# A change to a kernel

A Trainium2 kernel in raw Bass. Each change is traced through the code before it is run; then its result is given, and at the end why.

## The inputs

From the reference program:

~~~python
kernel_name = 'mk_xattn_ffn_d2_seqx_r8_fd5d6e'
~~~

The reference program's inputs, by name, type and shape:

~~~text
x: float32 [64, 64, 128]
ctx_1024: float32 [64, 64, 128]
mask_BxS2_fk1: float32 [64, 64]
mask_BxS2_if1: int32 [64, 64]
L0_xattn_Wq: float32 [128, 1024]
L0_xattn_Wkv: float32 [128, 2048]
L0_xattn_Wo: float32 [1024, 128]
L0_xattn_bo: float32 [128]
L0_ffn_gate_w: float32 [8, 128]
L0_ffn_W1: float32 [8, 192, 128]
L0_ffn_W2: float32 [8, 128, 96]
L0_ffn_Ws1: float32 [384, 128]
L0_ffn_Ws2: float32 [128, 192]
L1_xattn_Wq: float32 [128, 128]
L1_xattn_Wk: float32 [128, 128]
L1_xattn_Wv: float32 [128, 128]
L1_xattn_Wo: float32 [128, 128]
L1_xattn_bo: float32 [128]
L1_ffn_Wg: float32 [8, 128]
L1_ffn_W1: float32 [8, 341, 128]
L1_ffn_W2: float32 [8, 341, 128]
L1_ffn_W3: float32 [8, 128, 341]
~~~

## The kernel

This version passes the check below. Parts that the changes do not touch are left out, as marked.

~~~python
from contextlib import ExitStack
import numpy as np
import concourse.bass as bass
from concourse import mybir
F32 = mybir.dt.float32
F32R = mybir.dt.float32r
I32 = mybir.dt.int32
U32 = mybir.dt.uint32
ALU = mybir.AluOpType
ACT = mybir.ActivationFunctionType
AX_X = mybir.AxisListType.X
P = 128
B, S, D = 64, 64, 128
TOK = B * S
TILES = TOK // P
GROUPS = TILES // 2
GT = 2 * P
GB = GT // S
HEADS = 16
HP = HEADS // 2
# ... lines 21 to 23 left out
E = 8
# ... lines 25 to 34 left out
ROW = D + 2
# ... lines 36 to 42 left out
class Step:
    def __init__(self, first, reg=None, per=0):
        self.first, self.reg, self.per = first, reg, per
    def times(self, m, add=0):
        c = self.first * m + add
        return c if self.reg is None or not self.per * m else self.reg * (self.per * m) + c
    def plus(self, n):
        return Step(self.first + n, self.reg, self.per)
    def halved(self, add=0):
        c = (self.first + add) // 2
        return c if self.reg is None else self.reg * (self.per // 2) + c
    @property
    def parity(self):
        return self.first % 2
class Turn(Step):
    def __init__(self, first, reg, per, banks):
        Step.__init__(self, first, reg, per)
        self.banks = banks
        self.bank = first % banks
    def earlier(self, add=0):
        c = self.first // self.banks + add
        return c if self.reg is None else self.reg * (self.per // self.banks) + c
class Slots:
    def __init__(self, base, sizes, has, first_body, last_body, banks):
        self.sizes, self.has, self.banks, self.before = sizes, has, banks, {}
# ... lines 68 to 81 left out
def has_attn(g, part):
    return {"ln": 0 <= g + 2 < GROUPS, "X": 0 <= g + 1 < GROUPS, "QKa": 0 <= g + 1 < GROUPS,
            "QKb": 0 <= g + 1 < GROUPS, "Va": 0 <= g + 1 < GROUPS, "Vb": 0 <= g + 1 < GROUPS, "S": 0 <= g < GROUPS, "PTodd": 1 <= g <= GROUPS,
            "Wo": 1 <= g <= GROUPS, "tail": 1 <= g <= GROUPS, "PTeven": 0 <= g < GROUPS}[part]
# ... lines 86 to 88 left out
def has_route(g, part):
    gates, ranks, places = 0 <= g - 2 < GROUPS, 0 <= g - 3 < GROUPS, 0 <= g - 4 < GROUPS
    return {"gates": gates, "ranks": ranks, "places": places, "Xr": gates, "LR": gates or ranks}[part]
def has_attn_route(g, part):
    return has_route(g, part) if part in ("Xr", "LR") else has_attn(g, part)
def has_expert(j, part):
    return {"X": 0 <= j + 1 < NT, "U": 0 <= j < NT, "H": 0 <= j - 1 < NT, "O": 0 <= j - 2 < NT,
# ... lines 96 to 108 stand in the diff
                       LAST_BODY[_ph], RING[_ph % 2]))
EXPERT = Slots(SLOTS[1].end, [("X", 1), ("H", 1)], has_expert, -1, NT + 2, RING[1])
TILE_FIRST, TILE_UNROLL = 5, 8
# ... lines 112 to 124 stand in the diff
        v = load(tile, n) if load else None
        return lambda t: v[t.first - tile.first]
    def straight(bodies, lo, n):
        v = values(Step(lo), n)
        for j in bodies:
            body(Step(j), v)
# ... lines 131 to 139 left out
def build(nc, x, ctxT, maskT, mask_rows, imask_rows, wa, woa, boa, wfa, wfo,
          wbg, wob, bob, wfb, wfbo, cosT, sinT, hm, vm, cz, rc, rows_d, y_d, out, upto=4):
    phases = range(min(upto, 3))
    with ExitStack() as ctx:
        def sb(name, shape, dt=F32):
            return ctx.enter_context(nc.sbuf_tensor(name, shape, dt))
        def ps(name, shape):
            return ctx.enter_context(nc.psum_tensor(name, shape, F32))
        def sem(name):
            return ctx.enter_context(nc.semaphore(name))
        xs = sb("xs", [P, TILES, D])
        ident = sb("ident", [P, P])
# ... lines 152 to 181 left out
        kT = sb("kT", [P, 2, HP, GT])
# ... lines 183 to 204 left out
        ex2 = sb("ex2", [P, 2, 2])
        hot = sb("hot", [P, 2, 2, E])
        both = sb("both", [P, 2, E])
        cum = sb("cum", [P, 2, 2, E])
# ... lines 209 to 215 stand in the diff
        ntile = sb("ntile", [P, E])
        cume = sb("cume", [P, E])
        last = sb("last", [P, 1])
        idb = sb("idb", [P, 4], I32)
# ... lines 220 to 226 left out
        qr = v[:, 1, 1, 0:GT]
        oT1 = v[:, 1, 1, GT:2 * GT]
        hbuf = sm[:].rearrange("p a h q -> p (a h q)")[:, 0:4 * CH0].rearrange("p (n c) -> p n c", n=4)
        flat = pT[:].rearrange("p a h q -> p (a h q)")
        th = flat[:, 0:2 * CH0].rearrange("p (n c) -> p n c", n=2)
# ... lines 232 to 241 stand in the diff
        yl = [t[:].rearrange("p a h t -> p (a h t)").rearrange("p (n c) -> p n c", n=TILES) for t in (qT, kT)]
        hT = qT[:, 0].rearrange("p h t -> p (h t)")[:, 0:1024].rearrange("p (n c) -> p n c", n=2)
        (rc_number, rc_first, rc_pad, rc_padnum, rc_edge, rc_upto, rc_tile, rc_unused, rc_before, rc_ones) = (
            rcs[:, a:a + n] for a, n in zip(RC_AT, RC_SIZES))
        banks = ps("banks", [P, 8, 512])
        ST = banks[:, 0:4, :]
# ... lines 248 to 298 left out
        s.dve_waited = sem("dve_waited")
# ... lines 300 to 307 left out
        s.pads_zero = sem("pads_zero")
        s.r_bn_done = sem("r_bn_done")
# ... lines 310 to 317 left out
        s.route_step = sem("route_step")
# ... lines 319 to 326 stand in the diff
        s.pads_stored = sem("pads_stored")
# ... lines 328 to 342 left out
        def full(k):
            return ring_full[k.banks][k.bank]
        def free(k):
            return ring_free[k.banks][k.bank]
        w_landed = [s.w_landed0, s.w_landed1]
# ... lines 348 to 354 stand in the diff
        wchunks.append(wchunk(woa, big_h, big_l, 3072, 1024))
# ... lines 356 to 366 left out
        def turn_of(ph, g, part, n=0):
            return SLOTS[ph].turn(g, part, n)
# ... lines 369 to 374 left out
        def _(sp):
            def load_w(c):
                if c >= 2:
                    sp.wait_ge(s.w_split, c - 1)
                src, _, _, n = wchunks[c]
                sp.dma_start(wst[:, c % 2, 0:n], src).then_inc(w_landed[c % 2], 16)
            def loads(ph, g):
# ... lines 382 to 384 left out
                if g.first >= 0 or ph:
                    sp.wait_ge(s.cl_ready, g.times(1, a + 1))
                    sp.wait_ge(s.bias_ready, g.times(1, a + 1))
                sp.dma_start(cst[:, p, :], ctxT[:, bass.ds(g.times(GT, 2 * GT), GT)]).then_inc(ctx_in[p], 16)
                rows = mask_rows if ph == 0 else imask_rows
# ... lines 390 to 393 left out
            sp.dma_start(xs[:, 0:4, :], xd[:, 0:4, :]).then_inc(s.x_first, 16)
# ... lines 395 to 399 left out
            for dst, src in ((bo[0][:], boa), (bo[1][:], bob), (qmask[0:S, :], maskT), (qmask[S:P, :], maskT)):
                sp.dma_start(dst, src).then_inc(s.misc_in, 16)
            loads(0, Step(-1))
            sp.dma_start(xs[:, 4:TILES, :], xd[:, 4:TILES, :]).then_inc(s.x_rest, 16)
            load_w(4)
            load_w(5)
            for dst, src in ((ropec[:], cosT), (ropes[:], sinT), (headmask[:], hm), (causal[:], cz), (vmask[:], vm),
                             (wob_sb[:], wob), (w2a[:], wfo), (w2b[:], wfbo), (rcs[:], rc)):
                sp.dma_start(dst, src).then_inc(s.later_in, 16)
# ... lines 409 to 411 left out
            if upto > 2:
# ... lines 413 to 420 left out
                run_bodies(sp, 1, lambda g: loads(2, g), 2)
            sp.wait_ge(s.pads_ready, 1)
            _, behind = nc.values_load_multi_w_load_instructions(
                padi[0:1, 0:E], engines=[mybir.EngineType.SP], min_val=0, max_val=E * REG - P,
                skip_runtime_bounds_check_because="a place behind an expert's tokens")
# ... lines 426 to 433 stand in the diff
                    return
                if j.first >= 4:
                    sp.wait_ge(s.e_numbered, j.times(1, -3))
                sp.dma_start(xt[:, j.first % 4, :], rows_d[bass.ds(base(j), P), :]).then_inc(row_in[j.first % 4], 16)
# ... lines 438 to 443 left out
            for i in range(4):
                sp.wait_ge(e_stored[i], 16 * len(range(i, NT, 4)))
# ... lines 446 to 452 left out
            for c in range(4):
                sp.wait_ge(s.added, 2 * (c + 1))
                sp.dma_start(od[:, c * part:(c + 1) * part, :], xs[:, c * part:(c + 1) * part, :]).then_inc(s.stored, 16)
            sp.wait_ge(s.stored, 64)
        @block.gpsimd
        def _(pool):
            nc.gpsimd.memset(ident[:], 0.0).then_inc(s.fixed, 1)
# ... lines 460 to 467 left out
            def rstd_of(ph, g):
                n = ph * GROUPS + 2
                pool.wait_ge(s.ln_stats, g.times(1, n + 1))
                pool.sem_inc(s.pool_waited, 1)
# ... lines 472 to 484 left out
            def attn_body(ph, g):
# ... lines 486 to 493 stand in the diff
                    rstd_r_of(g)
                if has_attn(f, "S"):
                    centre(g.times(2, n), 0)
                if has_attn(f, "X") and ph == 2:
                    for u, dst in enumerate((qr, kT[:, (f + 1) % 2, 0, :])):
                        k = qk_turn(ph, g, u)
                        pool.wait_ge(free(k), k.earlier(1))
                        nc.gpsimd.tensor_tensor(dst, rope_t[:, 2 * u, :], rope_t[:, 2 * u + 1, :],
# ... lines 502 to 507 stand in the diff
                nc.gpsimd.indirect_dma_start(rows_d, bass.IndirectOffsetOnAxis(ap=index, axis=0), row, None
                                             ).then_inc(done, 16)
            def rstd_r_of(g):
                pool.wait_ge(s.r_stats, g.times(1, -1))
                pool.sem_inc(s.pool_waited, 1)
                nc.gpsimd.tensor_scalar(var_r[:, :], mv_r[:, :, 1], EPS, None, ALU.add).then_inc(s.r_var, 1)
                pool.wait_ge(s.r_var, g.times(1, -1))
# ... lines 515 to 527 stand in the diff
                    pool.wait_ge(s.e_copied, j.times(1, -2))
                    pool.sem_inc(s.pool_waited, 1)
# ... lines 530 to 538 left out
        def _(act):
            def take(k):
                act.wait_ge(full(k), k.earlier(1))
                return ST[:, k.bank, :]
            def copy(o, i):
                return nc.scalar.activation(o, i, ACT.Copy)
            def split_high(c):
                _, h, _, n = wchunks[c]
                act.wait_ge(w_landed[c % 2], 16 * (c // 2 + 1))
                copy(h, wst[:, c % 2, 0:n]).then_inc(s.w_high, 1)
            def x_high(ph, g):
                k = turn_of(ph, g, "X")
                copy(xh[:, (g.first + 1) % 2, :], take(k)[:, 0:GT]).then_inc(s.xh_ready, 1)
# ... lines 552 to 554 left out
            def probs_turned(ph, g, part, p):
                for u in range(2):
                    k = turn_of(ph, g, part, u)
                    copy(pT[:, p, 4 * u:4 * u + 4, :], take(k).rearrange("p (h q) -> p h q", h=4)
                         ).then_inc(free(k), 1)
# ... lines 560 to 567 left out
            def queries(g, pairs):
                for u in pairs:
                    k = qk_turn(0, g, 2 * u)
                    copy(qT[:, (g.first + 1) % 2, 2 * u:2 * u + 2, :], take(k).rearrange("p (h t) -> p h t", h=2)
                         ).then_inc(free(k), 1)
            def values(g, t):
                k = v_turn(0, g, 2 * t)
                copy(v[:, (g.first + 1) % 2, t, 0:512], take(k)).then_inc(free(k), 1)
            def attn_body(ph, g):
# ... lines 577 to 579 left out
                if has_attn(f, "X"):
                    b = (f + 1) % 2
                    x_high(ph, g)
                    act.wait_ge(ctx_in[b], g.plus(1).halved(a) * 16 + 16)
                    copy(ch[:, b, :], cst[:, b, :]).then_inc(s.ch_ready, 1)
# ... lines 585 to 591 left out
                    out_high(ph, g.times(2, n - 1), 1)
                if has_attn(f, "S"):
# ... lines 594 to 601 stand in the diff
                    k = turn_of(ph, g, "Wo")
                    nc.scalar.activation(yT[:, :], take(k)[:, 0:GT], ACT.Identity, bias=bo[ph // 2][:, 0:1]
                                         ).then_inc(free(k), 1)
                if has_attn(f, "Vb") and ph == 0:
                    values(g, 1)
# ... lines 607 to 615 stand in the diff
                f, lay = g.first, ph // 2
                cn, w, bl, bn = CHN0, CH0, BL0, BN0
                nj, m0 = 2 * cn, 0
                if has_ffn(f, "X"):
                    x_high(ph, g)
                    if f < 0:
                        logits_out(ST[:, turn_of(ph, g, "L").bank, :], g.times(1, 2))
                        gate_exp(g, 1)
                for j in range(nj):
# ... lines 625 to 630 left out
                    if has_ffn(f, "Tp" if j == 0 else "T0"):
# ... lines 632 to 635 left out
                        copy(hT[0:bl, (j + 1) % 2, 0:bn * P], i[0:bl, 0:bn * P]).then_inc(free(turned), 1)
                    if j == 0 and has_ffn(f, "X") and f >= 0:
                        logits_out(ST[:, turn_of(ph, g, "L").bank, :], g.times(1, 2))
                    if j == 3 and has_ffn(f, "X") and f >= 0:
                        gate_exp(g, 1)
            def route_high(g):
# ... lines 642 to 648 stand in the diff
            def expert_body(j, _):
                f = j.first
                if has_expert(f, "X"):
                    copy(xh[:, (f + 1) % 2, 0:P], take(EXPERT.turn(j, "X"))[:, 0:P]).then_inc(s.row_high, 1)
# ... lines 653 to 656 left out
                if has_expert(f, "H"):
# ... lines 658 to 660 left out
                    copy(hT[0:BL1, (f - 1) % 2, 0:BN1 * P], take(k)[0:BL1, 0:BN1 * P]).then_inc(free(k), 1)
            def logits_out(o, ready):
                act.wait_ge(s.lgt_ready, ready)
                copy(lgt[:, :], o[0:E, GT:2 * GT]).then_inc(s.lgt_copied, 1)
# ... lines 665 to 674 left out
        def _(dve):
            V = nc.vector
            def take(k):
                dve.wait_ge(full(k), k.earlier(1))
# ... lines 679 to 683 left out
            def ln_stats(ph, g):
                f, n = g.first, ph * GROUPS + 2
                if f == -2:
                    if ph == 0:
                        dve.wait_ge(s.x_first, 16)
                    elif ph % 2:
                        last = turn_of(ph - 1, Step(GROUPS), "tail", 2 - (ph + 1) // 2)
                        dve.wait_ge(free(last), last.earlier(1))
# ... lines 692 to 773 left out
            def values(g, t):
                k = v_turn(0, g, 2 * t + 1)
                V.tensor_copy(v[:, (g.first + 1) % 2, t, 512:1024], take(k)).then_inc(free(k), 1)
            def place_values(g):
# ... lines 778 to 783 left out
                ins.then_inc(free(k), 1)
# ... lines 785 to 789 left out
            def attn_body(ph, g):
                f, n, a = g.first, ph // 2 * TILES, ph // 2 * GROUPS
# ... lines 792 to 806 stand in the diff
                    route_stats(g)
                if has_attn(f, "S"):
                    mask_and_max(ph, g.times(2, n), g, 0)
                if has_attn(f, "X"):
                    if ph == 0:
                        for u in range(4):
                            k = qk_turn(0, g, 2 * u + 1)
                            V.tensor_copy(kT[:, b, 2 * u:2 * u + 2, :], take(k).rearrange("p (h t) -> p h t", h=2)
                                          ).then_inc(free(k), 1)
                    else:
                        if f >= 0:
                            dve.wait_ge(s.rope_done, g.times(2, 2))
                        for u in range(2):
                            k = qk_turn(ph, g, u)
                            i = take(k)
                            for r, tab in enumerate((ropec, ropes)):
                                ins = V.tensor_tensor(
                                    rope_t[:, 2 * u + r, :].rearrange("p (b k) -> p b k", b=GB),
                                    i[:, r * GT:(r + 1) * GT].rearrange("p (b k) -> p b k", b=GB),
# ... lines 826 to 831 stand in the diff
                    out_low(ph, g.times(2, n - 1), 1)
                if ph and has_route(f, "ranks"):
# ... lines 834 to 852 left out
                if has_attn(f, "tail"):
                    for u in range((2, 1)[ph // 2]):
# ... lines 855 to 857 left out
                        V.tensor_tensor(xg, take(k)[:, 0:n_t * D].rearrange("p (t d) -> p t d", t=n_t), xg, ALU.add
                                        ).then_inc(free(k), 1)
# ... lines 860 to 863 left out
            def gate_logits(ph, g):
                k = turn_of(ph, g, "L")
                V.tensor_copy(lg[:], take(k)[:, 0:2 * E].rearrange("p (t e) -> p t e", t=2)
                              ).then_inc(free(k), 1)
            def gate_top(ph, g):
                k = turn_of(ph, g, "L")
                dve.wait_ge(free(k), k.earlier(1))
                dve.sem_inc(s.dve_waited, 1)
# ... lines 872 to 902 left out
            def ffn_body(ph, g):
# ... lines 904 to 915 left out
                for j in range(nj):
# ... lines 917 to 919 left out
                    if has_ffn(f, "T0"):
                        m = g.times(nj, m0 + j)
                        gate, y, u, h = GY[:, j % 2, 0:w], GY[:, j % 2, 512:512 + w], ub[:, j % 2, 0:w], hbuf[:, j % 4, 0:w]
                        if j == 0:
                            dve.wait_ge(s.w_ready, g.times(1, lay * GROUPS + 1))
# ... lines 925 to 951 left out
            def route_link(counter, steps, g, ahead, before=0):
                done = [before]
                def step(ins):
                    done[0] += 1
                    ins.then_inc(counter, 1)
# ... lines 957 to 962 stand in the diff
                dve.wait_ge(s.r_bn_done, g.times(2, -2))
                dve.sem_inc(s.dve_waited, 1)
                V.bn_aggr(mv_r[:, 0, :], stats_r[:, 0, :])
                V.bn_aggr(mv_r[:, 1, :], stats_r[:, 1, :]).then_inc(s.r_stats, 1)
            def route_norm(g):
# ... lines 968 to 977 stand in the diff
            def route_low(g):
                k = turn_of(2, g, "Xr")
                b = g.parity
                dve.wait_ge(s.r_xh_ready, g.times(1, -1))
                V.tensor_tensor(xl[:, b, :], take(k)[:, 0:GT], xh[:, b, :].bitcast(F32), ALU.subtract).then_inc(free(k), 1)
            def route_take(g):
                k = turn_of(2, g.plus(-1), "LR")
                i = take(k)
                if has_route(g.first - 1, "gates"):
                    ins = V.tensor_copy(lg[:], i[:, 0:2 * E].rearrange("p (t e) -> p t e", t=2))
                if has_route(g.first - 1, "ranks"):
                    ins = V.tensor_tensor(rankb[:], i[:, 2 * E:4 * E].rearrange("p (t e) -> p t e", t=2),
                                          rc_first.unsqueeze(1).broadcast_to([P, 2, E]), ALU.add)
                ins.then_inc(free(k), 1)
            def route_places(g):
                k = turn_of(2, g.plus(-1), "LR")
                dve.wait_ge(free(k), k.earlier(1))
# ... lines 995 to 1001 stand in the diff
                dve.wait_ge(free(k), k.earlier(1))
                b = 1 - g.parity
                step, done = route_link(s.route_step, ROUTE_STEPS, g, -3)
                dve.sem_inc(s.dve_waited, 1)
# ... lines 1006 to 1015 left out
                                     topf[:, :, 0:2].unsqueeze(3).broadcast_to([P, 2, 2, E]), ALU.is_equal))
# ... lines 1017 to 1032 stand in the diff
                done = [0]
                def step(ins):
# ... lines 1035 to 1040 stand in the diff
                V.tensor_copy(padi[:], padf[:]).then_inc(s.pads_ready, 1)
                c = cmp[:, 0:E * TILES].rearrange("p (e n) -> p e n", e=E)
# ... lines 1043 to 1065 left out
            def expert_body(j, _):
# ... lines 1067 to 1071 left out
                if has_expert(f, "X"):
                    k = EXPERT.turn(j, "X")
                    dve.wait_ge(s.row_high, j.times(1, 2))
                    V.tensor_tensor(xl[:, (f + 1) % 2, 0:P], take(k)[:, 0:P], xh[:, (f + 1) % 2, 0:P].bitcast(F32),
                                    ALU.subtract).then_inc(free(k), 1)
                if has_expert(f, "H"):
                    i = f - 1
                    if i >= 4:
                        dve.wait_ge(e_stored[i % 4], Turn(i, j.reg, j.per, 4).earlier() * 16)
# ... lines 1081 to 1100 left out
            dve.sem_inc(s.x_added, 1)
# ... lines 1102 to 1104 left out
            dve.wait_ge(s.misc_in, MISC)
            for ph in phases:
# ... lines 1107 to 1116 stand in the diff
            add_places()
        @block.tensor
        def _(pe):
            T = nc.tensor
            def bank(k):
                if k.reg is not None or k.first >= k.banks:
                    pe.wait_ge(free(k), k.earlier())
                return ST[:, k.bank, :]
            def taken(k):
                pe.wait_ge(free(k), k.earlier(1))
            def waited():
                pe.sem_inc(s.pe_waited, 1)
# ... lines 1129 to 1132 left out
            def turn_x(ph, g):
                k = turn_of(ph, g, "X")
                o = bank(k)
                pe.wait_ge(s.xn_ready, g.times(1, ph * GROUPS + 2))
                for t in range(2):
                    ins = T.transpose(o[:, t * P:(t + 1) * P], xn[:, t, :], ident[:, :])
                ins.then_inc(full(k), 1)
            def project_qk(ph, g, turns):
                b = (g.first + 1) % 2
                for u in turns:
# ... lines 1143 to 1146 left out
                    if u == 1:
                        pe.wait_ge(s.cl_ready, g.times(1, ph // 2 * GROUPS + 2))
# ... lines 1149 to 1156 left out
                    ins.then_inc(full(k), 1)
# ... lines 1158 to 1206 left out
            def weight_values(ph, g, part, grp, t):
                lay = ph // 2
                tile = grp.times(2, lay * TILES + t)
                b = grp.parity
                for u in range(2):
                    taken(turn_of(ph, g, part, u))
                if ph == 0:
                    if not (grp.first == 0 and grp.reg is None and t == 0):
                        pe.wait_ge(s.ol_ready, tile)
                    waited()
                    for hp in range(HP):
                        for h2 in range(2):
                            for c in range(2):
                                h = 2 * hp + h2
                                ins = T.matmul(AO[h2 * 64:h2 * 64 + 64, c, hp * S:(hp + 1) * S],
                                               v[c * S:c * S + S, b, t, h * 64:(h + 1) * 64],
                                               pT[c * S:c * S + S, t, hp, h2 * 64:h2 * 64 + 64], start=True, stop=True)
                else:
                    pe.wait_ge(s.oh_ready, tile)
                    waited()
                    for j in range(4):
                        for r in range(4):
                            for c in range(2):
                                h = 4 * r + j
                                ins = T.matmul(AO[32 * r:32 * r + 32, c, 0:S],
                                               v[c * S:c * S + S, b, 0, t * 512 + j * D + 32 * r:t * 512 + j * D + 32 * r + 32],
                                               pT[c * S:c * S + S, t, h // 2, h % 2 * 64:h % 2 * 64 + 64],
                                               start=(j == 0), stop=(j == 3))
                ins.then_inc(s.attn_out, 1)
            def project_out(ph, g):
# ... lines 1237 to 1248 left out
                ins.then_inc(full(k), 1)
            def turn_back(ph, g):
                taken(turn_of(ph, g, "Wo"))
                for t in range(2):
# ... lines 1253 to 1256 left out
                    ins = T.transpose(o[:, a:a + P], yT[:, t * P:(t + 1) * P], ident[:, :])
                    if ph == 0 or t == 1:
                        ins.then_inc(full(k), 1)
            def turn_rows(g):
                k = turn_of(2, g, "Xr")
# ... lines 1262 to 1268 stand in the diff
                k = turn_of(2, g, "LR")
                o = bank(k)
                if has_route(f, "ranks"):
                    pe.wait_ge(s.choices, g.times(1, -2))
                    T.matmul(o[:, 2 * E:4 * E], rc_before, both[:].rearrange("p t e -> p (t e)"), start=True, stop=False)
                    ins = T.matmul(o[:, 2 * E:4 * E], rc_ones, cum[:, 1 - b].rearrange("p t e -> p (t e)"),
                                   start=False, stop=True)
                if has_route(f, "gates"):
                    taken(turn_of(2, g, "Xr"))
                    logits_turned(o, b, 5 * D + E)
                else:
                    ins.then_inc(full(k), 1)
            def attn_body(ph, g):
# ... lines 1282 to 1287 stand in the diff
                    project_qk(ph, g, range((6, 2)[ph // 2]))
                if has_attn(f, "PTodd"):
                    turn_probs(ph, g, "PTodd", g.plus(-1), 1)
# ... lines 1291 to 1294 left out
                if has_attn(f, "PTodd"):
# ... lines 1296 to 1303 stand in the diff
                    project_out(ph, g)
                if has_attn(f, "Vb") and ph == 0:
# ... lines 1306 to 1320 stand in the diff
            def logits_back(o, copied):
                pe.wait_ge(s.lgt_copied, copied)
                waited()
                for t in range(2):
                    ins = T.transpose(o[:, t * E:(t + 1) * E], lgt[:, t * P:(t + 1) * P], ident[0:E, 0:E])
                return ins
            def ffn_body(ph, g):
# ... lines 1328 to 1334 left out
                if kl and f < 0:
# ... lines 1336 to 1338 left out
                    logits_back(gate_bank, g.times(1, 2)).then_inc(full(kl), 1)
                for j in range(nj):
# ... lines 1341 to 1350 left out
                    if has_ffn(f, "Tp" if j == 0 else "T0"):
# ... lines 1352 to 1357 left out
                        ins.then_inc(full(k), 1)
# ... lines 1359 to 1488 left out
~~~

## The check

Each version is built for the chip and then run in the instruction-level simulator with its race detector on. The run must end, and the outputs must be finite and agree with the reference within bounds. A version can fail by a data race, a semaphore race, a deadlock, NaN or inf, wrong values, a read of memory that it has not written, or a refusal by the build. The simulator fills memory that was never written with NaN and refuses most reads of bytes that still belong to an earlier tile. The race detector takes semaphore waits and drains, with what follows from them, as order. Queue order serves between TensorE's matmuls and transposes, except in the row-tile case below; on another engine it does not order a compute instruction's write after an earlier compute instruction's read, whatever the distance. It also counts as data races, when nothing orders them, two engines on one PSUM bank and 32-partition quadrant, reads included; two matmuls from different row tiles of one tiling mode into one bank and quadrant; and two Pool instructions in which different Q7 cores both read or both write the same 16 partitions, the cores being counted from each operand's start partition. A wait on an engine's compute instruction covers its earlier compute instructions. Most reads of SBUF or PSUM bytes last written under another tensor's name are refused, padding included.

## Change 1, to the kernel above

~~~diff
--- before.py
+++ after.py
@@ -96,13 +96,13 @@
             "Y": 0 <= j - 3 < NT}[part]
 RING = (4, 2)
 LAST_BODY = (GROUPS, GROUPS, GROUPS + 3)
-LOOP_FIRST, LOOP_PAIRS = (1, 1, 5), (6, 6, 4)
+LOOPS = ((1, 6, 2), (1, 6, 2), (6, 2, 4))
 SLOTS = []
 for _ph in range(3):
     _lay = _ph // 2
     if _ph % 2 == 0:
         _sizes = [("X", 1), ("QKa", (6, 2)[_lay]), ("PTodd", 2), ("QKb", (2, 0)[_lay]), ("Va", (2, 1)[_lay]),
-                  ("Xr", _lay), ("Wo", 1), ("Vb", (2, 0)[_lay]), ("PTeven", 2), ("tail", (2, 1)[_lay]), ("LR", _lay)]
+                  ("Wo", 1), ("Vb", (2, 0)[_lay]), ("PTeven", 2), ("Xr", _lay), ("tail", (2, 1)[_lay]), ("LR", _lay)]
     else:
         _sizes = [("X", 1), ("Tp", 1), ("L", 1), ("T0", 1), ("T", 2 * CHN0 - 2)]
     SLOTS.append(Slots(SLOTS[_ph - 2].end if _lay else 0, _sizes, (has_attn_route, has_ffn)[_ph % 2], -2,
@@ -112,13 +112,13 @@
 TILE_TURNS = (NT - 1 - TILE_FIRST) // TILE_UNROLL
 TILE_END = TILE_FIRST + TILE_TURNS * TILE_UNROLL
 def run_bodies(eng, first, body, ph):
-    start, pairs = LOOP_FIRST[ph], LOOP_PAIRS[ph]
+    start, turns, unroll = LOOPS[ph]
     for g in range(first, start):
         body(Step(g))
-    with eng.Fori(0, pairs) as i:
-        for p in range(2):
-            body(Step(start + p, i, 2))
-    for g in range(start + 2 * pairs, LAST_BODY[ph] + 1):
+    with eng.Fori(0, turns) as i:
+        for p in range(unroll):
+            body(Step(start + p, i, unroll))
+    for g in range(start + turns * unroll, LAST_BODY[ph] + 1):
         body(Step(g))
 def run_tiles(eng, body, load=None):
     def values(tile, n):
@@ -209,7 +209,7 @@
         rankb = sb("rankb", [P, 2, E])
         prod = sb("prod", [P, 2, 2, E])
         slotf = sb("slotf", [P, 2, 2])
-        slot = sb("slot", [P, 2, 4], I32)
+        slot = sb("slot", [P, 4, 4], I32)
         count = sb("count", [P, E])
         padf = sb("padf", [P, E])
         padi = sb("padi", [P, E], I32)
@@ -232,10 +232,11 @@
         ub = kT[:, 0].rearrange("p h t -> p (h t)")[:, 0:2 * CH0].rearrange("p (n c) -> p n c", n=2)
         lgt = yT[0:E, :]
         vf = v[:].rearrange("p a b c -> p (a b c)")
-        rows = kT[:, 0].rearrange("p h t -> p (h t)")[:, GT:GT + 8 * ROW].rearrange("p (b t k c) -> p b t k c", b=2, t=2, k=2)
+        rows = kT[:].rearrange("p a h t -> p a (h t)")[:, :, GT:GT + 8 * ROW].rearrange(
+            "p a (b t k c) -> p a b t k c", b=2, t=2, k=2)
         xt = vf[:, 8 * ROW:12 * ROW].rearrange("p (n c) -> p n c", n=4)
         yb = vf[:, 12 * ROW:12 * ROW + 4 * D].rearrange("p (n c) -> p n c", n=4)
-        padr = kT[:, 1].rearrange("p h t -> p (h t)")[:, GT:GT + 8 * ROW].rearrange("p (e c) -> p e c", e=E)
+        padr = vf[:, 12 * ROW + 4 * D:20 * ROW + 4 * D].rearrange("p (e c) -> p e c", e=E)
         cmp = flat[:, 2 * CH0:2 * CH0 + NTAB * (E + 7)]
         tj, te, tb, used, alt, tab_e, tab_b = (cmp[:, NTAB * (E + i):NTAB * (E + i + 1)] for i in range(7))
         tab_e, tab_b = tab_e.bitcast(I32), tab_b.bitcast(I32)
@@ -319,8 +320,6 @@
         s.place_step = sem("place_step")
         s.rows_ready = sem("rows_ready")
         s.rows_copied = sem("rows_copied")
-        s.scattered0 = sem("scattered0")
-        s.scattered1 = sem("scattered1")
         s.counted = sem("counted")
         s.table_step = sem("table_step")
         s.pads_ready = sem("pads_ready")
@@ -348,7 +347,9 @@
         ctx_in = [s.ctx_in0, s.ctx_in1]
         mrow_in = [s.mrow_in0, s.mrow_in1]
         MISC, LATER = 16 * 4, 16 * 9
-        scattered = [s.scattered0, s.scattered1]
+        scattered = [sem(f"scattered{i}") for i in range(4)]
+        def rows_of(n):
+            return rows[:, n % 2, n // 2 % 2]
         def wchunk(src, h, l, a, n, b=0):
             return src[:, b:b + n], h[:, a:a + n], l[:, a:a + n], n
         wchunks = [wchunk(wa, big_h, big_l, c * 1024, 1024, c * 1024) for c in range(3)]
@@ -426,8 +427,8 @@
             for e in range(E):
                 sp.dma_start(rows_d[bass.ds(behind[e], P), :], padr[:, e, :]).then_inc(s.pads_stored, 16)
             sp.wait_ge(s.tables, 1)
-            for p in range(2):
-                sp.wait_ge(scattered[p], GROUPS // 2 * 4 * 16)
+            for n in range(4):
+                sp.wait_ge(scattered[n], GROUPS // 4 * 4 * 16)
             sp.wait_ge(s.pads_stored, E * 16)
             def load_rows(j, base):
                 if not has_expert(j.first, "U"):
@@ -486,8 +487,6 @@
                 f, n = g.first, ph // 2 * TILES
                 if has_attn(f, "PTodd"):
                     normalise(g.times(2, n - 1), 1)
-                if ph:
-                    scatter_rows(g)
                 if has_attn(f, "ln"):
                     rstd_of(ph, g)
                 if ph and has_route(f, "gates"):
@@ -502,6 +501,8 @@
                                                 ALU.add).then_inc(s.rope_done, 1)
                 if has_attn(f, "S"):
                     normalise(g.times(2, n), 0)
+                if ph:
+                    scatter_rows(g)
                 if has_attn(f, "S"):
                     centre(g.times(2, n + 1), 1)
             def scatter(index, row, done):
@@ -515,13 +516,13 @@
                 nc.gpsimd.tensor_tensor(rstd_r[:, :], var_r[:, :], mhalf[:, 0:2], ALU.pow).then_inc(s.r_rstd, 1)
             def scatter_rows(g):
                 if has_route(g.first, "places"):
-                    b = g.parity
+                    n = (g.first - 4) % 4
                     pool.wait_ge(s.rows_copied, g.times(1, -3))
                     pool.wait_ge(s.rows_ready, g.times(1, -3))
                     pool.sem_inc(s.pool_waited, 1)
                     for t in range(2):
                         for k in range(2):
-                            scatter(slot[:, b, 2 * t + k:2 * t + k + 1], rows[:, b, t, k, :], scattered[b])
+                            scatter(slot[:, n, 2 * t + k:2 * t + k + 1], rows_of(n)[:, t, k, :], scattered[n])
             def expert_body(j, _):
                 if has_expert(j.first, "Y"):
                     b = (j.first - 3) % 4
@@ -594,8 +595,6 @@
                     exp(g.times(2, n), 0)
                 if ph and has_route(f, "ranks"):
                     route_exp(g)
-                if ph and has_route(f, "gates"):
-                    route_high(g)
                 if has_attn(f, "Va") and ph == 0:
                     values(g, 0)
                 if has_attn(f, "Wo"):
@@ -607,9 +606,11 @@
                 if has_attn(f, "PTeven"):
                     probs_turned(ph, g, "PTeven", 0)
                 if ph and has_route(f, "gates"):
-                    logits_out(ST[:, turn_of(ph, g, "LR").bank, :], g.times(1, GROUPS - 1))
+                    route_high(g)
                 if has_attn(f, "PTeven"):
                     out_high(ph, g.times(2, n), 0)
+                if ph and has_route(f, "gates"):
+                    logits_out(ST[:, turn_of(ph, g, "LR").bank, :], g.times(1, GROUPS - 1))
                 for c in chunks_at(ph, f if g.reg is None else None):
                     split_high(c)
             def ffn_body(ph, g):
@@ -642,7 +643,8 @@
                 b = g.parity
                 copy(xh[:, b, :], take(turn_of(2, g, "Xr"))[:, 0:GT]).then_inc(s.r_xh_ready, 1)
                 act.wait_ge(s.r_xn_ready, g.times(1, -1))
-                copy(rows[:, b, :, 1, 0:D], rows[:, b, :, 0, 0:D]).then_inc(s.rows_copied, 1)
+                r = rows_of(g.first - 2)
+                copy(r[:, :, 1, 0:D], r[:, :, 0, 0:D]).then_inc(s.rows_copied, 1)
             def route_exp(g):
                 act.wait_ge(s.route_exp_in, g.times(1, -2))
                 nc.scalar.activation(ex2[:], ex2[:], ACT.Exp).then_inc(s.route_exp, 1)
@@ -792,15 +794,13 @@
                 b = (f + 1) % 2
                 if has_attn(f, "PTodd"):
                     sum_inverse(ph, g.times(2, n - 1), g.plus(-1), 1)
-                if ph and has_route(f - 1, "LR"):
-                    route_take(g)
                 if has_attn(f, "X"):
                     x_low(ph, g)
                     dve.wait_ge(s.ch_ready, g.times(1, a + 2))
                     V.tensor_tensor(cl[:, b, :], cst[:, b, :], ch[:, b, :].bitcast(F32), ALU.subtract
                                     ).then_inc(s.cl_ready, 1)
-                if ph and has_route(f, "places"):
-                    route_places(g)
+                if ph and has_route(f - 1, "LR"):
+                    route_take(g)
                 if has_attn(f, "ln"):
                     ln_stats(ph, g)
                 if ph and has_route(f, "gates"):
@@ -826,6 +826,8 @@
                                     tab[:, :].unsqueeze(1).broadcast_to([P, GB, S]), ALU.mult)
                             ins.then_inc(free(k), 1)
                     masks(ph, g)
+                if ph and has_route(f, "places"):
+                    route_places(g)
                 if has_attn(f, "ln"):
                     ln_norm(ph, g)
                 if has_attn(f, "PTodd"):
@@ -957,6 +959,9 @@
                     dve.wait_ge(counter, g.times(steps, ahead * steps + done[0]))
                 return step, done
             def route_stats(g):
+                k = turn_of(2, g.plus(-1), "tail")
+                dve.wait_ge(free(k), k.earlier(1))
+                dve.sem_inc(s.dve_waited, 1)
                 for t in range(2):
                     V.bn_stats(stats_r[:, t, :], xs[:, bass.ds(g.times(2, t - 4), 1), :].rearrange("p a d -> p (a d)")
                                ).then_inc(s.r_bn_done, 1)
@@ -968,10 +973,11 @@
                 b = g.parity
                 dve.wait_ge(s.r_rstd, g.times(1, -1))
                 dve.wait_ge(s.r_stats, g.times(1, -1))
-                if g.first >= 4:
-                    dve.wait_ge(scattered[b], g.halved(-2) * 64)
+                n = g.first - 2
+                if n >= 4:
+                    dve.wait_ge(scattered[n % 4], Turn(n, g.reg, g.per, 4).earlier() * 64)
                 for t in range(2):
-                    ins = V.tensor_scalar(rows[:, b, t, 0, 0:D],
+                    ins = V.tensor_scalar(rows_of(n)[:, t, 0, 0:D],
                                           xs[:, bass.ds(g.times(2, t - 4), 1), :].rearrange("p a d -> p (a d)"),
                                           mv_r[:, t, 0:1], rstd_r[:, t:t + 1], ALU.subtract, ALU.mult)
                 ins.then_inc(s.r_xn_ready, 1)
@@ -995,7 +1001,7 @@
                 step, done = route_link(s.place_step, PLACE_STEPS, g, -4)
                 step(V.tensor_tensor(prod[:], hot[:], rankb[:].unsqueeze(2).broadcast_to([P, 2, 2, E]), ALU.mult))
                 step(V.tensor_reduce(slotf[:], prod[:], AX_X, ALU.add))
-                V.tensor_copy(slot[:, g.parity, :], slotf[:].rearrange("p t k -> p (t k)")).then_inc(s.rows_ready, 1)
+                V.tensor_copy(slot[:, (g.first - 4) % 4, :], slotf[:].rearrange("p t k -> p (t k)")).then_inc(s.rows_ready, 1)
                 assert done[0] == PLACE_STEPS
             def route_choose(g):
                 k = turn_of(2, g.plus(-1), "LR")
@@ -1017,16 +1023,15 @@
                 step(V.tensor_tensor(both[:], hot[:, :, 0, :], hot[:, :, 1, :], ALU.add))
                 step(V.tensor_tensor(cum[:, b, 1, :], cum[:, b, 0, :], both[:, 0, :], ALU.add))
                 V.tensor_tensor(cum[:, 1 - b, 0, :], cum[:, b, 1, :], both[:, 1, :], ALU.add).then_inc(s.choices, 1)
-                V.tensor_copy(rows[:, b, :, :, D + 1],
+                V.tensor_copy(rows_of(g.first - 3)[:, :, :, D + 1],
                               rc_number.rearrange("p (t k) -> p t k", k=2)[:, bass.ds(g.times(2, -6), 2), :])
                 assert done[0] == CHOOSE_STEPS
             def route_weights(g):
-                b = 1 - g.parity
                 step, done = route_link(s.route_step, ROUTE_STEPS, g, -3, CHOOSE_STEPS)
                 dve.wait_ge(s.route_exp, g.times(1, -2))
                 step(V.tensor_reduce(gs[:, :], ex2[:], AX_X, ALU.add))
                 step(V.reciprocal(gr[:, :], gs[:, :]))
-                V.scalar_tensor_tensor(out=rows[:, b, :, :, D], in0=ex2[:], scalar=0.5,
+                V.scalar_tensor_tensor(out=rows_of(g.first - 3)[:, :, :, D], in0=ex2[:], scalar=0.5,
                                        in1=gr[:, :].unsqueeze(2).broadcast_to([P, 2, 2]), op0=ALU.mult, op1=ALU.mult)
                 assert done[0] == ROUTE_STEPS
             def make_tables():
@@ -1035,6 +1040,9 @@
                     done[0] += 1
                     ins.then_inc(s.table_step, 1)
                     dve.wait_ge(s.table_step, done[0])
+                V.memset(padr[:], 0.0).then_inc(s.pads_zero, 1)
+                dve.wait_ge(s.pads_zero, 2)
+                V.tensor_copy(padr[:, :, D + 1], rc_padnum)
                 dve.wait_ge(s.counted, 1)
                 step(V.tensor_copy(count[:], AO[:, 0, 0:E]))
                 step(V.tensor_tensor(padf[:], count[:], rc_pad, ALU.add))
@@ -1107,10 +1115,8 @@
                 if ph == 1:
                     dve.wait_ge(s.later_in, LATER)
                 if ph == 2:
-                    V.memset(cum[:], 0.0)
-                    V.memset(padr[:], 0.0).then_inc(s.pads_zero, 1)
+                    V.memset(cum[:], 0.0).then_inc(s.pads_zero, 1)
                     dve.wait_ge(s.pads_zero, 1)
-                    V.tensor_copy(padr[:, :, D + 1], rc_padnum).then_inc(s.pads_zero, 1)
                 run_bodies(dve, -2, lambda g: (attn_body, ffn_body)[ph % 2](ph, g), ph)
             make_tables()
             run_tiles(dve, expert_body)
@@ -1262,7 +1268,7 @@
                 o = bank(k)
                 pe.wait_ge(s.r_xn_ready, g.times(1, -1))
                 for t in range(2):
-                    ins = T.transpose(o[:, t * P:(t + 1) * P], rows[:, g.parity, t, 0, 0:D], ident[:, :])
+                    ins = T.transpose(o[:, t * P:(t + 1) * P], rows_of(g.first - 2)[:, t, 0, 0:D], ident[:, :])
                 ins.then_inc(full(k), 1)
             def route(g):
                 f, b = g.first, g.parity
@@ -1282,6 +1288,9 @@
                 f = g.first
                 if has_attn(f, "X"):
                     turn_x(ph, g)
+                if ph and has_route(f - 1, "gates"):
+                    k = turn_of(2, g.plus(-1), "LR")
+                    logits_back(ST[:, k.bank, :], g.times(1, GROUPS - 2)).then_inc(full(k), 1)
                 if has_attn(f, "S"):
                     scores(ph, g, 0)
                 if has_attn(f, "QKa"):
@@ -1296,8 +1305,6 @@
                     weight_values(ph, g, "PTodd", g.plus(-1), 1)
                 if has_attn(f, "S"):
                     scores(ph, g, 1)
-                if ph and has_route(f, "gates"):
-                    turn_rows(g)
                 if has_attn(f, "Va") and ph == 0:
                     project_v(ph, g, (0,))
                 if has_attn(f, "Wo"):
@@ -1306,15 +1313,14 @@
                     project_v(ph, g, (1,))
                 if has_attn(f, "PTeven"):
                     turn_probs(ph, g, "PTeven", g, 0)
+                if ph and has_route(f, "gates"):
+                    turn_rows(g)
                 if has_attn(f, "tail"):
                     turn_back(ph, g)
+                if has_attn(f, "PTeven"):
+                    weight_values(ph, g, "PTeven", g, 0)
                 if ph and has_route(f, "LR"):
                     route(g)
-                if has_attn(f, "PTeven"):
-                    weight_values(ph, g, "PTeven", g, 0)
-                if ph and has_route(f, "gates"):
-                    k = turn_of(2, g, "LR")
-                    logits_back(ST[:, k.bank, :], g.times(1, GROUPS - 1)).then_inc(full(k), 1)
             def logits_turned(o, b, a):
                 split_product(o[0:E, GT:2 * GT], sml_h[:, a:a + E], sml_l[:, a:a + E], xh[:, b, :], xl[:, b, :]
                               ).then_inc(s.lgt_ready, 1)
~~~

### Trace

1. The hunks, in order.
- `LOOPS` replaces `LOOP_FIRST`/`LOOP_PAIRS`; phase 2 becomes bodies up to 5 straight, a loop 6..13 in two trips of four, then 14..19. `Xr` moves behind `PTeven` in the slot order.
- `run_bodies` takes turns and unroll.
- `slot` becomes [P,4,4]; `rows` spans both halves of `kT`; `padr` moves to `vf`.
- Four `scattered` semaphores and `rows_of`; SP waits on four of them.
- Pool: `scatter_rows` moves behind `normalise(even)` and indexes by `n`.
- ACT: `route_high` moves behind PTeven, `logits_out` behind `out_high`; the rows copy is re-addressed.
- DVE: `route_take` moves behind `x_low`, `route_places` behind `masks`; `route_stats` gains a tail wait; `route_norm`, places, choose and weights are re-addressed; the `padr` fill moves into `make_tables`; the `cum` memset now carries `pads_zero`.
- PE: `logits_back` moves into the next body, `turn_rows` behind `turn_probs(even)`, `route` behind `weight_values(even)`.

2. Loop range. GROUPS = 16. In bodies 6..13, "ln" (g+2 < 16), X, S, gates, ranks and places all hold, so each trip is uniform. The tail covers 14..19, and 6+2·4 = 14. `halved` gives `reg*2` with per 4, and parity is static. Phases 0 and 1 keep start 1, six trips of two. Layer 1 uses 1+2+2+1+1+2+1+1+1 = 12 turns a body, 48 a trip, a multiple of 4. The bodies of `Slots` and `chunks_at` are left out. Body 13 enters the loop and body 5 is unchanged in phase 2 only if no chunk hangs on them; the printed lines do not show this.

3. Do slot order and PE order agree? PE: X, QKa, PTodd, Va, Wo, PTeven, Xr, tail, LR. The list is the same. Numbering LR(g-1) as 0: X=1, QKa=2,3, PTodd=4,5, Va=6, Wo=7, PTeven=8,9, Xr=10, tail=11, LR=12. PTodd's first turn reuses the bank of LR(g-1), so it needs `route_take(g)`. That needs `logits_back`, which PE issues right after `turn_x`, before PTodd. DVE reaches `route_take` after `x_low`, which needs X and `ch_ready`. No cycle there.

4. Counts of the moved `logits_back`. Body 2: `route` makes `lgt_ready` 16+1 = 17; `logits_out` waits 2+15 = 17. Body 3: `logits_back` waits `g.times(1, GROUPS - 2)` = 17. Last: body 17 routes gates, and body 18 runs `logits_back` since `has_route(17,"gates")`. In body 18 `route` has ranks only and increments full itself. Each LR turn gets one full.

5. `lgt` is `yT[0:E]`. Could Wo's activation in body g+1 overwrite it before PE reads it? ACT waits full(Wo), whose matmuls follow `logits_back` in TensorE order, and the wait covers the earlier ones. In the other direction, `turn_back(g)` reads `yT` before `route(g)`, and `logits_out` waits `lgt_ready`. Both directions are ordered.

6. `xh`/`xl` of parity g%2. `route_high(g)` writes `xh`; `x_high(g+1)` rewrites it. ACT passed `logits_out(g)` in between, which follows the logits matmuls, and those follow `taken(Xr)`, hence DVE's read. `x_low(g+1)` rewrites `xl` after full(X, g+1), behind `route(g)` on PE. Safe.

7. `rows` reuse. n = g-2. At g=6, n=4: `Turn(4, reg, 4, 4).earlier()` = 1+i, times 64. Trip 0 waits 64 on semaphore 0 (scatter 0, issued in body 4); trip 1, n=8, waits 128; body 17, n=15, waits 3·64 = 192. Scatter n+4 cannot be issued before that wait, so no foreign increment meets it. SP waits 4·4·16 = 256 each; groups 0..15 give four batches each. The scatter waits `rows_copied`, which follows full(Xr), so PE's read is covered. A scatter's `(first-4)%4` names the same buffer as `first-2` and `first-3` in their bodies, since both indices depend on n mod 4.

8. `slot` n%4 is rewritten in body n+8. DVE waited `scattered` for n in `route_norm` of body n+6. Covered. Last case: slot 3 in body 19, waited in body 17.

9. `rows` bytes: each `kT` half holds 256+8·130 = 1296 of 2048 elements. Rotated keys take columns 0..255. The second half's range was `padr` before, which now leaves. All 130 columns are written before a scatter: norm, ACT copy, `D+1` in choose, `D` in weights.

10. `padr` at vf 2072..3111: `yb` ends at 1560+512 = 2072, touching but not overlapping. It covers most of `v[:,1,0]` and 40 columns of `qr`. The last value read is body 16's odd tile (group 15) and the last `qr` read is in body 14; DVE passed the tail of body 16, whose full on PE comes after both. `oT1` starts at 3328. `pads_zero`: `cum` gives 1, `padr` gives 2, and the wait is for 2. `D+1` is written before `padi`, whose `pads_ready` SP awaits, which covers it. Name and dtype are those of `xt`, already filled by DMA from `rows_d`.

11. `route_places` left the body start; what did its waits cover? `route_stats` reads `xs` tiles 2g-4, 2g-3, which are tail(g-1)'s output. The new wait on free(tail, g-1) covers that add; at g=2 it names tail(1), at g=17 tail(16), both existing. Does `hot` survive until the later `route_places`? `route_choose` is not among the printed lines between the old and new places, and stands no earlier than the ranks block. `hot`, `rankb` and `prod` reads are closed by `place_step` waits; `slotf`'s read is followed by choose's `route_step` waits before the next body.

12. Pool: the scatter needs `rows_ready` from DVE before `ln_norm`, and `rows_copied` from body g-2. Pool's later `centre(odd)` does not precede either. `var_r` is rewritten after `r_stats(g)`, which follows DVE's `r_rstd` wait of the body before. No cycle.

13. `turn_rows` now follows PTeven. If DVE ran `route_low` before `sum_inverse` of the even tile, PE, Pool and DVE would form a cycle. Both calls lie in left-out lines, so this stays open. With `route_low` later, PE's `route` waits for `taken(Xr)`, and ACT takes PTeven before Xr as PE fills them.

14. PSUM: the LR bank is touched by PE, then ACT after `lgt_ready`, then PE after `lgt_copied`, then DVE after full. The ranks group has ended before the logits start. The page on PSUM in the Trainium skill says a start clears bits and not data, so columns 2E:4E survive until `route_take`.

15. Weighing: no printed line yields a fault. The riskiest new access is `route_norm` writing four-deep `rows`, closed by `dve.wait_ge(scattered[n % 4], Turn(n, g.reg, g.per, 4).earlier() * 64)`. The remaining risk is the unseen place of `route_low` (a deadlock) and the unseen chunk schedule. A pass is forecast.

Verdict before the run: it passes the check (chance of passing: 72 in 100).

### Result

The version passed the check.

## Why change 1 passed

A near version failed with a data race:

~~~text
RaceCondition: Single-core race (core 0)
READ(xs) without proper synchronization with prior op WRITE(xs) which is DVE instruction #2223, but this READ is only synchronized with DVE instructions through #2222.
Prior Instruction I-4525 : DVE TensorTensor wait:S[full_4_0]>=128 out=[dt.float32@xs_set+3840:[[4096, 128], [1, 256]]] in=[dt.float32@banks_set:[[4096, 128], [1, 256]], dt.float32@xs_set+3840:[[4096, 128], [1, 256]]] op=AluOpType.add  update:S[free_4_0]++1
Current Instruction I-4529 : DVE BNStats out=[dt.float32@stats_r_set:[[12, 128], [1, 6]]] in=[dt.float32@xs_set+3840:[[4096, 128], [1, 128]]]  update:S[r_bn_done]++1
~~~

From that version to this one (the hunks that bear on the fault; 16 others are left out):

~~~diff
--- before.py
+++ after.py
@@ -958,4 +960,7 @@
                 return step, done
             def route_stats(g):
+                k = turn_of(2, g.plus(-1), "tail")
+                dve.wait_ge(free(k), k.earlier(1))
+                dve.sem_inc(s.dve_waited, 1)
                 for t in range(2):
                     V.bn_stats(stats_r[:, t, :], xs[:, bass.ds(g.times(2, t - 4), 1), :].rearrange("p a d -> p (a d)")
~~~

The easiest place to break was the read of `xs` in `route_stats`. Body g takes statistics of tiles 2g-4 and 2g-3, which the tail add of body g-1 has just written, also on DVE.

In the passing kernel `route_places` stood before `route_stats`. Its `step(...)` waits on `place_step` followed DVE instructions issued after that add, and by the stated check "A wait on an engine's compute instruction covers its earlier compute instructions". The change moves `route_places` behind `masks`, so those waits go. The new lines replace them: `k = turn_of(2, g.plus(-1), "tail")` and `dve.wait_ge(free(k), k.earlier(1))`.

The near version has the move but not the wait. Its message names the pair. The write is the add at `xs_set+3840`, 256 elements, `update:S[free_4_0]++1`; the read is `BNStats` at the same offset. 3840/128 is tile 30, so this is body 17 reading what body 16's tail wrote. Body 17 has no `ln`, `X`, `S` or `PTodd`. Bodies 2 to 16 are likely ordered by waits in that work.

The deciding rule is the message's: DVE was synchronized only through #2222, one short of #2223. The Trainium skill agrees that Vector program order, even with its DRAIN, does not make a same-engine read-after-write safe. Four-deep `rows` is kept by the `scattered[n % 4]` wait in `route_norm`.

On a chip. No chip run of this version is shown, and a pass in the simulator leaves that open.

The trace in hindsight. Step 11 decided it: it asked what the moved `route_places` had covered, found that `xs` tiles 2g-4 and 2g-3 are the output of tail(g-1), and closed this with the new wait on `free(tail)`, checked at g=2 and g=17. The near version failed at exactly that last case.

Recounted: 12 turns a body, waits of 64, 128 and 192, SP's 256, `lgt_ready` 17, `padr` at 2072 to 3111.

Step 15 ranked the `rows` reuse as riskiest; the near run shows the risk at step 11's wait. Step 2 (chunk schedule), step 11 (the place of `route_choose`) and step 13 (the place of `route_low`) rested on left-out lines; the pass settles all three for this version in the simulator.

To carry over. When a block with waits on its own engine's instructions is moved later, list the earlier writes those waits also covered, and check the first and last bodies, where neighbouring work and its waits are absent.
